# A change to a kernel

A Trainium2 kernel in raw Bass. Each change is traced through the code before it is run; then its result is given, and at the end why.

## The inputs

The reference program's inputs, by name, type and shape:

~~~text
r_ds_input: float32 [2048, 13]
r_sp_input: int32 [2048, 26]
L0_rec_emb_tables: float32 [26, 12500, 32]
L0_rec_lin_tables: float32 [26, 12500, 1]
L0_rec_lin_w: float32 [1, 13]
L0_rec_lin_b: float32 [1]
L0_rec_w1: float32 [256, 45]
L0_rec_b1: float32 [256]
L0_rec_w2: float32 [128, 256]
L0_rec_b2: float32 [128]
L0_rec_fw: float32 [1, 128]
L0_rec_fb: float32 [1]
~~~

## The kernel

This version passes the check below. Lines that stand in the diff are not repeated here, as marked.

~~~python
import concourse.bass as bass
from concourse import mybir
from contextlib import ExitStack
def build_deep_fm(nc, dense_rows, sparse, cols, table, tabs, w1x, w2t, b2c, fwc, wlx, out):
    fp32 = mybir.dt.float32
    bf16 = mybir.dt.bfloat16
    fp16 = mybir.dt.float16
    f32r = mybir.dt.float32r
    i32 = mybir.dt.int32
    ALU = mybir.AluOpType
# ... lines 11 to 17 stand in the diff
    W = table.shape[1]
    E = W - 1
    H1 = w1x.shape[1]
# ... lines 21 to 27 stand in the diff
    assert tabs.shape[2] == TW
# ... lines 29 to 67 stand in the diff
    ctx = ExitStack()
    with ctx:
        def sb(name, shape, dt=fp32):
            return ctx.enter_context(nc.sbuf_tensor(name, shape, dt))
        def pb(name, shape, dt=fp32):
            return ctx.enter_context(nc.psum_tensor(name, shape, dt))
        def sem(name):
            return ctx.enter_context(nc.semaphore(name))
        field_base = sb("field_base", [P, F], i32)
# ... lines 77 to 86 stand in the diff
        col_chunk = sb("col_chunk", [R, P], i32)
        col_code = sb("col_code", [R, 2, P], fp16)
        codes = [sb(f"codes{k}", [P, 2, N], fp16) for k in range(3)]
        distance = sb("distance", [P, ACT_GATES, N], bf16)
        gates = sb("gates", [P, SLOTS, N], f32r)
        key_i = sb("key_i", [P, 2, CHUNKS], i32)
        key_of = sb("key_of", [P, CHUNKS])
        minus_key = sb("minus_key", [P, CHUNKS])
        one = sb("one", [P, 1])
        part_i = sb("part_i", [P, 1], i32)
        sub_i = sb("sub_i", [P, 1], i32)
        sub_id = sb("sub_id", [P, 1])
        stage = sb("stage", [P, TW])
        high = [sb(f"high{k}", [P, CHUNKS, PARTS, M], f32r) for k in range(2)]
        low = [sb(f"low{k}", [P, CHUNKS, PARTS, M], f32r) for k in range(2)]
# ... lines 102 to 108 stand in the diff
        w2_sb = sb("w2_sb", [P, HC, H2])
# ... lines 110 to 129 stand in the diff
        made_ident = sem("made_ident")
        consts_made = sem("consts_made")
        fold_step = sem("fold_step")
        idx_step = sem("idx_step")
        idx_set = sem("idx_set")
# ... lines 135 to 140 stand in the diff
        act_gates = sem("act_gates")
        gates_used = sem("gates_used")
        picked = sem("picked")
        summed = sem("summed")
        picked_squared = sem("picked_squared")
        sq_summed = sem("sq_summed")
        gathered = [sem(f"gathered{k}") for k in range(RING)]
        gathered_end = sem("gathered_end")
        squared = sem("squared")
        reduced = sem("reduced")
        folded = sem("folded")
        sums_squared = sem("sums_squared")
        lin_copied = sem("lin_copied")
        x_made = sem("x_made")
        h1_done = sem("h1_done")
        h1_made = sem("h1_made")
        h2_done = sem("h2_done")
# ... lines 158 to 180 stand in the diff
                src = codes_dram[:, f * TILES + b * TB:f * TILES + (b + 1) * TB, :].rearrange("q t p -> q (t p)")
                sp.dma_start(codes[j % 3][:, :, :], src.unsqueeze(0).broadcast_to([P, 2, N])
                             ).then_inc(codes_in[j % 3], 16)
# ... lines 184 to 202 stand in the diff
            pool.iota(part_i[:, :], pattern=[[0, 1]], base=0, channel_multiplier=1).then_inc(made_ids, 1)
            pool.iota(key_i[:, 0, :], pattern=[[P, CHUNKS]], base=0, channel_multiplier=1).then_inc(made_ids, 1)
            pool.iota(key_i[:, 1, :], pattern=[[-P, CHUNKS]], base=0, channel_multiplier=-1).then_inc(made_ids, 1)
            pool.memset(ident[:, :], 0.0).then_inc(made_ident, 1)
            pool.wait_ge(made_ident, 1)
            pool.affine_select(out=ident[:, :], in_=ident[:, :], compare_op=ALU.not_equal, fill=1.0,
                               base=0, pattern=[[-1, P]], channel_multiplier=1).then_inc(made_ident, 1)
            for t in range(TILES):
                if t < 2:
                    pool.wait_ge(idx_set, t + 1)
# ... lines 213 to 220 stand in the diff
                    ).then_inc(gathered_end if t == LAST and g >= SPLIT else gathered[t % RING], 16)
        @block.vector
        def _(dve):
            def table_rows(step, t0, t1):
                c = slice(t0 * F, t1 * F)
                nc.vector.tensor_scalar(idx_wrap[:, c], idx_raw[:, c], 0, CATS, ALU.is_lt,
                                        ALU.mult).then_inc(idx_step, 1)
                dve.wait_ge(idx_step, step + 1)
                nc.vector.scalar_tensor_tensor(idx_wrap[:, c], idx_raw[:, c], CATS - 1, idx_wrap[:, c], ALU.min,
                                               ALU.add).then_inc(idx_step, 1)
                dve.wait_ge(idx_step, step + 2)
                nc.vector.scalar_tensor_tensor(
# ... lines 233 to 251 stand in the diff
                into = acc[:, b, :, :] if f == 0 else cand[j % 2][0:M, :, :]
                dve.wait_ge(gates_used, (j + 1) * CHUNKS)
                nc.vector.scalar_tensor_tensor(
                    into, codes[j % 3][0:M, SUB, :].unsqueeze(1).broadcast_to([M, PARTS, N]), sub_id[0:M, 0:1],
                    cand[j % 2][0:M, :, :], ALU.is_equal, ALU.mult).then_inc(picked, 1)
                if f > 0:
                    dve.wait_ge(picked, j + 1)
                    nc.vector.tensor_tensor(acc[:, b, :, :], acc[:, b, :, :], cand[j % 2][0:M, :, :],
                                            ALU.add).then_inc(summed, 1)
            def add_squares(j):
                f, b = JOBS[j]
                dve.wait_ge(picked_squared, j + 1)
                if f > 0:
# ... lines 265 to 289 stand in the diff
            nc.vector.scalar_tensor_tensor(col_wrap[:, :], col_raw[:, :], CATS - 1, col_wrap[:, :], ALU.min,
                                           ALU.add).then_inc(col_step, 1)
            dve.wait_ge(col_step, 2)
            nc.vector.tensor_scalar(col_raw[:, :], col_wrap[:, :], 0, None, ALU.max).then_inc(col_step, 1)
            dve.wait_ge(col_step, 3)
            nc.vector.tensor_scalar(col_hi[:, :], col_raw[:, :], 7, None, ALU.arith_shift_right).then_inc(col_step, 1)
            nc.vector.tensor_scalar(col_wrap[:, :], col_raw[:, :], P - 1, None, ALU.bitwise_and).then_inc(col_step, 1)
            dve.wait_ge(col_step, 5)
            nc.vector.tensor_scalar(col_raw[:, :], col_hi[:, :], 373, None, ALU.mult).then_inc(col_step, 1)
            dve.wait_ge(col_step, 6)
            nc.vector.tensor_scalar(col_chunk[:, :], col_raw[:, :], 12, None, ALU.arith_shift_right).then_inc(col_step, 1)
            dve.wait_ge(col_step, 7)
            nc.vector.scalar_tensor_tensor(col_code[:, KEY, :], col_chunk[:, :], P, col_wrap[:, :], ALU.mult,
# ... lines 303 to 377 stand in the diff
                    act.wait_ge(picked, j + 1)
                    nc.scalar.activation(sq_acc[:, b, :, :], acc[:, b, :, :], ACT.Square).then_inc(picked_squared, 1)
                else:
                    act.wait_ge(summed, j + 1 - BLOCKS)
                    nc.scalar.activation(cand[j % 2][0:M, :, :], cand[j % 2][0:M, :, :], ACT.Square).then_inc(picked_squared, 1)
            def square_rows(t, at, f0, f1):
                if at >= 1:
                    act.wait_ge(reduced, 2 * at)
                nc.scalar.activation(
                    squares[:, f0 * E:f1 * E].rearrange("p (f e) -> p f e", e=E),
                    rows[t % RING][:, f0 * W:f1 * W].rearrange("p (f w) -> p f w", w=W)[:, :, 0:E],
                    ACT.Square).then_inc(squared, 1)
# ... lines 390 to 398 stand in the diff
                nc.scalar.activation(h1[:, c, w], (H1A, H1B)[c][m][:, w], ACT.Relu).then_inc(h1_made, 1)
            def relu2(m):
                w = COLS[m]
                act.wait_ge(h2_done, m + 1)
# ... lines 403 to 479 stand in the diff
                f, b = JOBS[j]
                g = j * CHUNKS + k
                if k < DVE_GATES:
# ... lines 483 to 522 stand in the diff
            def layer2(m):
                w = COLS[m]
                pe.wait_ge(h1_made, m * HC + HC)
                for k in range(HC):
                    last = nc.tensor.matmul(H2P[m][:, w], w2_sb[:, k, :], h1[:, k, w], start=(k == 0), stop=(k == HC - 1))
                last.then_inc(h2_done, 1)
            def layer3(m):
                w = COLS[m]
                c = slice(BLOCK[m] * N + w.start, BLOCK[m] * N + w.stop)
# ... lines 532 to 537 stand in the diff
                elif j >= BLOCKS + 2:
                    pe.wait_ge(sq_summed, j - 1 - BLOCKS)
                for k in range(CHUNKS):
                    chunk(j, k)
                    if (j, k) in STEPS:
# ... lines 543 to 553 stand in the diff
                            layer3(m)
                        else:
# ... lines 556 to 579 stand in the diff
    import concourse.bacc as bacc
    from concourse.bass_utils import run_bass_kernel_spmd
    ds, sp, emb, lin, lin_w, lin_b, w1, b1, w2, b2, fw, fb = (np.asarray(a) for a in (
        r_ds_input, r_sp_input, L0_rec_emb_tables, L0_rec_lin_tables, L0_rec_lin_w, L0_rec_lin_b,
        L0_rec_w1, L0_rec_b1, L0_rec_w2, L0_rec_b2, L0_rec_fw, L0_rec_fb))
    B = sp.shape[0]
    F, C, E = emb.shape
    H1, H2 = w1.shape[0], w2.shape[0]
    P, M = 128, 7
    J, PARTS, CHUNKS = 11, 3, 9
    zero = np.zeros((1, H1), w1.dtype)
    one = np.ones((1, 1), w1.dtype)
    both = np.concatenate([emb, lin], axis=2)
    def by_lo(a):
        m, c, w = a.shape
        a = np.concatenate([a, np.zeros((m, CHUNKS * J * P - c, w), a.dtype)], axis=1)
        a = a.reshape(m, CHUNKS, J, P, PARTS, w // PARTS).transpose(0, 3, 1, 4, 2, 5)
        a = a.reshape(m, P, CHUNKS, PARTS, J * (w // PARTS))
        a = np.concatenate([a, np.zeros((m, P, CHUNKS, PARTS, 1), a.dtype)], axis=4)
        return np.ascontiguousarray(a).reshape(m, P, CHUNKS * PARTS * (J * (w // PARTS) + 1))
    arrays = {
        "dense_rows": np.concatenate([np.ascontiguousarray(ds.T), np.ones((2, B), ds.dtype)], axis=0),
        "sparse": np.ascontiguousarray(sp.reshape(B // P, P, F).transpose(1, 0, 2)).reshape(P, (B // P) * F),
# ... lines 603 to 613 stand in the diff
           for n, a in arrays.items()]
    out = nc.dram_tensor("out", (ds.shape[0], 1), mybir.dt.float32, kind="ExternalOutput").ap()
    build_deep_fm(nc, *aps, out)
    return run_bass_kernel_spmd(nc, [arrays], core_ids=[0]).results[0]["out"]
~~~

## The check

Each version is built for the chip and then run in the instruction-level simulator with its race detector on. The run must end, and the outputs must be finite and agree with the reference within bounds. A version can fail by a data race, a semaphore race, a deadlock, NaN or inf, wrong values, a read of memory that it has not written, or a refusal by the build. The simulator fills memory that was never written with NaN and refuses most reads of bytes that still belong to an earlier tile. The race detector takes semaphore waits and drains, with what follows from them, as order. Queue order serves between TensorE's matmuls and transposes, except in the row-tile case below; on another engine it does not order a compute instruction's write after an earlier compute instruction's read, whatever the distance. It also counts as data races, when nothing orders them, two engines on one PSUM bank and 32-partition quadrant, reads included; two matmuls from different row tiles of one tiling mode into one bank and quadrant; and two Pool instructions in which different Q7 cores both read or both write the same 16 partitions, the cores being counted from each operand's start partition. A wait on an engine's compute instruction covers its earlier compute instructions. Most reads of SBUF or PSUM bytes last written under another tensor's name are refused, padding included.

## Change 1, to the kernel above

~~~diff
--- before.py
+++ after.py
@@ -11,7 +11,7 @@
     ACT = mybir.ActivationFunctionType
     AX = mybir.AxisListType
     P = 128
-    X, B = dense_rows.shape[0] + 33, dense_rows.shape[1]
+    X, B = w1x.shape[0], dense_rows.shape[1]
     TILES = B // P
     F = sparse.shape[1] // TILES
     CATS = table.shape[0] // F
@@ -21,7 +21,6 @@
     H2 = w2t.shape[1]
     HC = H1 // P
     MMF = tabs.shape[0]
-    GF = F - MMF
     J, PARTS, CW, CHUNKS = 11, 3, 11, 9
     M = J * CW + 1
     TW = CHUNKS * PARTS * M
@@ -29,39 +28,42 @@
     TB = 4
     N = TB * P
     BLOCKS = TILES // TB
+    PEF = [MMF - 1, MMF - 1, MMF, MMF]
+    GF = [F - PEF[t // TB] for t in range(TILES)]
+    GMAX = max(GF)
+    SQ, SUM, BOTH = slice(0, E), slice(E, 2 * E), slice(E, E + W)
+    LIN = slice(2 * E, 2 * E + 1)
+    V = E + W
     RING = 3
     SLOTS = 18
     R = MMF * TILES
-    DVE_GATES = 5
+    DVE_GATES = 4
     ACT_GATES = CHUNKS - DVE_GATES
     FIRST_ACT = 2
     PIECES = 3
     PC = CHUNKS // PIECES
+    CS = PARTS * M
+    def casts_until(f, k):
+        return k + 1 if f == 0 else CHUNKS + (f - 1) * PIECES + k // PC + 1
     KEY, SUB = range(2)
-    JOBS = [(f, b) for f in range(MMF - 2) for b in range(BLOCKS)]
-    FULL = len(JOBS)
-    JOBS += [(MMF - 2, 0), (MMF - 2, 1), (MMF - 1, 0), (MMF - 1, 1),
-             (MMF - 2, 2), (MMF - 1, 2), (MMF - 2, 3), (MMF - 1, 3)]
+    JOBS = [(f, b) for f in range(MMF) for b in range(BLOCKS) if f < PEF[b]]
     NJ = len(JOBS)
-    LAST_OF = [JOBS.index((MMF - 1, b)) for b in range(BLOCKS)]
-    CASTS = {}
-    for f in range(1, MMF - 1):
-        for g in range(PIECES):
-            CASTS[(f - 1) * BLOCKS + g] = [(f, g)]
-    CASTS[FULL] = [(MMF - 1, 0), (MMF - 1, 1)]
-    CASTS[FULL + 1] = [(MMF - 1, 2)]
-    TILE_AT = {}
-    for t in range(12):
-        TILE_AT[2 * t + 2] = t
-    TILE_AT[25], TILE_AT[26], TILE_AT[27] = 12, 13, 14
+    FIRST_OF = [min(j for j, (g, b) in enumerate(JOBS) if g == f) for f in range(MMF)]
+    LAST_OF = [JOBS.index((PEF[b] - 1, b)) for b in range(BLOCKS)]
+    CASTS = {FIRST_OF[f - 1] + g: (f, g) for f in range(1, MMF) for g in range(PIECES)}
+    TILE_AT = {2 * t + 2: t for t in range(11)}
+    TILE_AT[23], TILE_AT[24], TILE_AT[25] = 11, 12, 13
     LAST = TILES - 1
-    SPLIT = GF - 4
+    SPLIT = GF[LAST] - 3
+    def gathered_until(t):
+        return 16 * sum(GF[u] for u in range(t % RING, t + 1, RING))
     F1, F2, L1A, L1B, L2, L3 = range(6)
-    J0 = FULL + 4
-    STEPS = {(J0, 0): (0, F1), (J0, 4): (0, F2), (J0, 7): (0, L1A), (J0 + 1, 0): (0, L1B), (J0 + 1, 2): (0, L2),
-             (J0 + 1, 4): (0, L3), (J0 + 1, 6): (1, F1), (J0 + 2, 0): (1, F2), (J0 + 2, 2): (1, L1A),
-             (J0 + 2, 4): (1, L1B), (J0 + 2, 6): (1, L2), (J0 + 2, 8): (1, L3), (J0 + 3, 0): (2, F1),
-             (J0 + 3, 2): (2, F2), (J0 + 3, 4): (2, L1A), (J0 + 3, 6): (2, L1B), (J0 + 3, 8): (2, L2)}
+    A0, A1 = LAST_OF[0] + 2, LAST_OF[0] + 3
+    STEPS = {(A0, 0): (0, F1), (A0, 2): (0, F2), (A0, 5): (0, L1A), (A0, 7): (0, L1B),
+             (A1, 0): (0, L2), (A1, 2): (0, L3), (A1, 4): (1, F1), (A1, 6): (1, F2),
+             (A1 + 1, 0): (1, L1A), (A1 + 1, 2): (1, L1B), (A1 + 1, 4): (1, L2), (A1 + 1, 6): (1, L3),
+             (NJ - 1, 6): (2, F1), (NJ - 1, 8): (2, F2)}
+    assert A1 + 1 == NJ - 2
     COLS = [slice(0, N)] * 3 + [slice(0, N - P), slice(N - P, N)]
     BLOCK = [0, 1, 2, 3, 3]
     codes_dram = nc.dram_tensor("codes_dram", (2, R, P), fp16).ap()
@@ -77,10 +79,9 @@
         idx_raw = sb("idx_raw", [P, TILES * F], i32)
         idx_wrap = sb("idx_wrap", [P, TILES * F], i32)
         row_idx = sb("row_idx", [P, TILES * F], i32)
-        rows = [sb(f"rows{k}", [P, GF * W]) for k in range(RING)]
-        squares = sb("squares", [P, GF * E])
-        g_sum = sb("g_sum", [P, TILES + 1, W])
-        g_sq = sb("g_sq", [P, TILES + 1, E])
+        rows = [sb(f"rows{k}", [P, GMAX * W]) for k in range(RING)]
+        squares = sb("squares", [P, GMAX * E])
+        sums = sb("sums", [P, TILES + 1, V])
         col_raw = sb("col_raw", [R, P], i32)
         col_wrap = sb("col_wrap", [R, P], i32)
         col_hi = sb("col_hi", [R, P], i32)
@@ -102,7 +103,9 @@
         acc = sb("acc", [M, BLOCKS, PARTS, N])
         sq_acc = sb("sq_acc", [M, BLOCKS, PARTS, N])
         ident = sb("ident", [P, P])
-        fold = sb("fold", [P, PARTS, W])
+        ident16 = sb("ident16", [P, P], fp16)
+        fold = sb("fold", [P, PARTS, V])
+        fold_sq = sb("fold_sq", [P, PARTS, E + 1])
         fold_part = sb("fold_part", [P, CW])
         xT = sb("xT", [X, B])
         w1_sb = sb("w1_sb", [X, H1])
@@ -110,20 +113,23 @@
         b2_sb = sb("b2_sb", [H2, 1])
         fw_sb = sb("fw_sb", [H2, 1])
         wl_sb = sb("wl_sb", [X, 1])
-        h1 = stage[:, 0:HC * N].rearrange("p (c n) -> p c n", n=N)
-        h2 = stage[:, HC * N:(HC + 1) * N]
-        sum_sq = stage[0:E, (HC + 1) * N:(HC + 2) * N]
-        y = stage[0:1, (HC + 2) * N:(HC + 2) * N + B] if TW >= (HC + 2) * N + B else sb("y", [1, B])
+        h1 = sb("h1", [P, HC, N])
+        h2 = sb("h2", [P, N])
+        sum_sq = sb("sum_sq", [2 * E, N])
+        y = sb("y", [1, 2, N])
         cand = [pb(f"cand{k}", [P, PARTS, N]) for k in range(2)]
         bank_a = pb("bank_a", [P, N])
         bank_b = pb("bank_b", [P, N])
-        SUM_BANK = [bank_b] * 3 + [bank_a] * 2
-        H1A, H1B, H2P, YP = ([bank_b] * 3 + [cand[k][:, q, :]] * 2 for k, q in ((0, 0), (0, 1), (0, 2), (1, 0)))
+        TOTAL = [bank_b, bank_b, bank_b, bank_a, cand[0][:, 1, :]]
+        H1A = [bank_b, bank_b, cand[0][:, 0, :], cand[1][:, 0, :], cand[1][:, 0, :]]
+        H1B = [bank_b, bank_b, cand[0][:, 1, :], cand[1][:, 1, :], cand[1][:, 1, :]]
+        H2P = [bank_b, bank_b, cand[0][:, 2, :], cand[1][:, 2, :], cand[1][:, 2, :]]
+        YP = [bank_b, bank_b, bank_b, cand[0][:, 0, :], cand[0][:, 2, :]]
         idx_in = sem("idx_in")
         cols_in = sem("cols_in")
         weights_in = sem("weights_in")
         stage_in = sem("stage_in")
-        first_in = [sem(f"first_in{g}") for g in range(PIECES)]
+        first_in = [sem(f"first_in{c}") for c in range(CHUNKS)]
         codes_out = sem("codes_out")
         codes_in = [sem(f"codes_in{k}") for k in range(3)]
         made_ids = sem("made_ids")
@@ -135,6 +141,7 @@
         col_step = sem("col_step")
         high_made = sem("high_made")
         low_made = sem("low_made")
+        key_spread = sem("key_spread")
         key_copied = sem("key_copied")
         distance_made = sem("distance_made")
         dve_gates = sem("dve_gates")
@@ -158,23 +165,22 @@
         h2_made = sem("h2_made")
         y_done = sem("y_done")
         y_made = sem("y_made")
-        stored = sem("stored")
+        stored = [sem(f"stored{k}") for k in range(2)]
         block = ctx.enter_context(nc.Block())
         @block.sync
         def _(sp):
             sp.dma_start(idx_raw[:, :], sparse).then_inc(idx_in, 16)
             sp.dma_start(col_raw[:, :], cols).then_inc(cols_in, 16)
-            S = TW // PIECES
-            for g in range(PIECES):
-                sp.dma_start(stage[:, g * S:(g + 1) * S], tabs[0, :, g * S:(g + 1) * S]).then_inc(first_in[g], 16)
-            sp.dma_start(xT[W:X, :], dense_rows).then_inc(weights_in, 16)
+            for c in range(CHUNKS):
+                sp.dma_start(stage[:, c * CS:(c + 1) * CS], tabs[0, :, c * CS:(c + 1) * CS]).then_inc(first_in[c], 16)
+            sp.wait_ge(col_step, 9)
+            sp.dma_start(codes_dram.rearrange("q r p -> r q p"), col_code[:, :, :]).then_inc(codes_out, 16)
+            sp.dma_start(xT[V:X, :], dense_rows).then_inc(weights_in, 16)
             sp.dma_start(w1_sb[:, :], w1x).then_inc(weights_in, 16)
             sp.dma_start(w2_sb[:, :, :], w2t.rearrange("(c p) n -> p c n", p=P)).then_inc(weights_in, 16)
             sp.dma_start(b2_sb[:, :], b2c).then_inc(weights_in, 16)
             sp.dma_start(fw_sb[:, :], fwc).then_inc(weights_in, 16)
             sp.dma_start(wl_sb[:, :], wlx).then_inc(weights_in, 16)
-            sp.wait_ge(col_step, 9)
-            sp.dma_start(codes_dram.rearrange("q r p -> r q p"), col_code[:, :, :]).then_inc(codes_out, 16)
             sp.wait_ge(codes_out, 16)
             def load_codes(j):
                 f, b = JOBS[j]
@@ -184,19 +190,17 @@
             for j in range(3):
                 load_codes(j)
             for f in range(1, MMF):
-                sp.wait_ge(low_made, f * PIECES)
+                sp.wait_ge(low_made, casts_until(f - 1, CHUNKS - 1))
                 sp.dma_start(stage[:, :], tabs[f, :, :]).then_inc(stage_in, 16)
-                for j in range((f - 1) * BLOCKS + 3, min(f * BLOCKS + 3, NJ)):
+                for j in range(FIRST_OF[f - 1] + 3, min(FIRST_OF[f] + 3, NJ)):
                     sp.wait_ge(picked, j - 2)
                     load_codes(j)
-            for j in range((MMF - 1) * BLOCKS + 3, NJ):
-                sp.wait_ge(picked, j - 2)
-                load_codes(j)
             for m in range(BLOCKS + 1):
                 sp.wait_ge(y_made, m + 1)
                 c = slice(BLOCK[m] * N + COLS[m].start, BLOCK[m] * N + COLS[m].stop)
-                sp.dma_start(out[c, :].rearrange("n o -> o n"), y[:, c]).then_inc(stored, 16)
-            sp.wait_ge(stored, 16 * (BLOCKS + 1))
+                sp.dma_start(out[c, :].rearrange("n o -> o n"), y[:, m % 2, COLS[m]]).then_inc(stored[m % 2], 16)
+            sp.wait_ge(stored[0], 16 * 3)
+            sp.wait_ge(stored[1], 16 * 2)
         @block.gpsimd
         def _(pool):
             pool.iota(field_base[:, :], pattern=[[CATS, F]], base=0, channel_multiplier=0).then_inc(made_ids, 1)
@@ -213,8 +217,8 @@
                 if t >= RING:
                     pool.wait_ge(reduced, 2 * (t - RING + 1))
                 pool.nop(nofuse=True)
-                for g in range(GF):
-                    at = t * F + MMF + g
+                for g in range(GF[t]):
+                    at = t * F + F - GF[t] + g
                     pool.indirect_dma_start(
                         out=rows[t % RING][:, g * W:(g + 1) * W], out_offset=None, in_=table[:, :],
                         in_offset=bass.IndirectOffsetOnAxis(ap=row_idx[:, at:at + 1], axis=0),
@@ -233,19 +237,21 @@
                     row_idx[:, c].rearrange("p (t f) -> p t f", f=F), idx_wrap[:, c].rearrange("p (t f) -> p t f", f=F),
                     0, field_base[:, :].unsqueeze(1).broadcast_to([P, t1 - t0, F]), ALU.max, ALU.add).then_inc(idx_set, 1)
             def make_gates(j, k0, k1):
-                dve.wait_ge(key_copied, j + 1)
+                if j == 0:
+                    dve.wait_ge(key_spread, 1)
+                else:
+                    dve.wait_ge(key_copied, j)
                 for k in range(k0, k1):
                     g = j * CHUNKS + k
                     if g >= SLOTS:
                         dve.wait_ge(gates_used, g - SLOTS + 1)
                     nc.vector.tensor_scalar(gates[:, g % SLOTS, :], bank_a[:, :], key_of[:, k:k + 1], None,
                                             ALU.is_equal).then_inc(dve_gates, 1)
-            def low_piece(f, g):
-                dve.wait_ge(high_made, f * PIECES + g + 1)
-                c = slice(g * PC, (g + 1) * PC)
-                s = slice(g * PC * PARTS * M, (g + 1) * PC * PARTS * M)
-                nc.vector.tensor_tensor(low[f % 2][:, c, :, :].rearrange("p c q m -> p (c q m)"), stage[:, s],
-                                        high[f % 2][:, c, :, :].rearrange("p c q m -> p (c q m)"),
+            def low_piece(f, c0, c1):
+                dve.wait_ge(high_made, casts_until(f, c1 - 1))
+                nc.vector.tensor_tensor(low[f % 2][:, c0:c1, :, :].rearrange("p c q m -> p (c q m)"),
+                                        stage[:, c0 * CS:c1 * CS],
+                                        high[f % 2][:, c0:c1, :, :].rearrange("p c q m -> p (c q m)"),
                                         ALU.subtract).then_inc(low_made, 1)
             def pick(j):
                 f, b = JOBS[j]
@@ -265,25 +271,21 @@
                     nc.vector.tensor_tensor(sq_acc[:, b, :, :], sq_acc[:, b, :, :], cand[j % 2][0:M, :, :],
                                             ALU.add).then_inc(sq_summed, 1)
             def sum_rows(t, at, f0, f1):
-                nc.vector.tensor_reduce(g_sum[:, at, :], rows[t % RING][:, f0 * W:f1 * W]
+                nc.vector.tensor_reduce(sums[:, at, BOTH], rows[t % RING][:, f0 * W:f1 * W]
                                         .rearrange("p (f w) -> p w f", w=W), AX.X, ALU.add).then_inc(reduced, 1)
                 dve.wait_ge(squared, at + 1)
-                nc.vector.tensor_reduce(g_sq[:, at, :], squares[:, f0 * E:f1 * E]
+                nc.vector.tensor_reduce(sums[:, at, SQ], squares[:, f0 * E:f1 * E]
                                         .rearrange("p (f e) -> p e f", e=E), AX.X, ALU.add).then_inc(reduced, 1)
             def make_x(m):
                 w = COLS[m]
                 c = slice(BLOCK[m] * N + w.start, BLOCK[m] * N + w.stop)
                 dve.wait_ge(sums_squared, m + 1)
-                dve.wait_ge(folded, 2 * m + 2)
-                nc.vector.tensor_tensor(xT[0:E, c], sum_sq[:, w], bank_b[0:E, w], ALU.subtract).then_inc(x_made, 1)
+                nc.vector.tensor_tensor(xT[SUM, c], sum_sq[SUM, w], TOTAL[m][SQ, w], ALU.subtract).then_inc(x_made, 1)
             dve.wait_ge(idx_in, 16)
             dve.wait_ge(made_ids, 1)
             table_rows(0, 0, 1)
-            nc.vector.memset(one[:, :], 1.0).then_inc(consts_made, 1)
-            dve.wait_ge(made_ids, 4)
-            nc.vector.tensor_copy(key_of[:, :], key_i[:, 0, :]).then_inc(consts_made, 1)
-            nc.vector.tensor_copy(minus_key[:, :], key_i[:, 1, :]).then_inc(consts_made, 1)
-            nc.vector.tensor_scalar(sub_i[:, :], part_i[:, :], 373, None, ALU.mult).then_inc(consts_made, 1)
+            dve.wait_ge(made_ident, 2)
+            nc.vector.tensor_copy(ident16[:, :], ident[:, :]).then_inc(consts_made, 1)
             dve.wait_ge(cols_in, 16)
             nc.vector.tensor_scalar(col_wrap[:, :], col_raw[:, :], 0, CATS, ALU.is_lt, ALU.mult).then_inc(col_step, 1)
             dve.wait_ge(col_step, 1)
@@ -303,75 +305,89 @@
                                            ALU.add).then_inc(col_step, 1)
             nc.vector.scalar_tensor_tensor(col_code[:, SUB, :], col_chunk[:, :], -J, col_hi[:, :], ALU.mult,
                                            ALU.add).then_inc(col_step, 1)
+            dve.wait_ge(made_ids, 4)
+            nc.vector.tensor_copy(key_of[:, :], key_i[:, 0, :]).then_inc(consts_made, 1)
+            nc.vector.tensor_copy(minus_key[:, :], key_i[:, 1, :]).then_inc(consts_made, 1)
+            nc.vector.memset(one[:, :], 1.0).then_inc(consts_made, 1)
+            dve.wait_ge(consts_made, 4)
+            for k in range(CHUNKS):
+                low_piece(0, k, k + 1)
+                if k < DVE_GATES:
+                    make_gates(0, k, k + 1)
             table_rows(2, 1, TILES)
-            dve.wait_ge(consts_made, 4)
+            nc.vector.tensor_scalar(sub_i[:, :], part_i[:, :], 373, None, ALU.mult).then_inc(consts_made, 1)
+            dve.wait_ge(consts_made, 5)
             nc.vector.tensor_scalar(sub_i[:, :], sub_i[:, :], 12, None, ALU.arith_shift_right).then_inc(consts_made, 1)
-            dve.wait_ge(consts_made, 5)
+            dve.wait_ge(consts_made, 6)
             nc.vector.tensor_copy(sub_id[:, :], sub_i[:, :]).then_inc(consts_made, 1)
+            make_gates(1, 0, DVE_GATES)
             nc.vector.memset(fold[:, :, :], 0.0).then_inc(fold_step, 1)
-            dve.wait_ge(made_ident, 2)
+            nc.vector.memset(fold_sq[:, :, :], 0.0).then_inc(fold_step, 1)
             nc.vector.tensor_reduce(fold_part[:, :], ident[:, 0:J * CW].rearrange("p (s j) -> p j s", j=CW), AX.X,
                                     ALU.add).then_inc(fold_step, 1)
-            dve.wait_ge(fold_step, 2)
+            dve.wait_ge(fold_step, 3)
             for q in range(PARTS):
-                nc.vector.tensor_copy(fold[:, q, q * CW:(q + 1) * CW], fold_part[:, :]).then_inc(fold_step, 1)
-            dve.wait_ge(consts_made, 6)
-            low_piece(0, 0)
-            make_gates(0, 0, DVE_GATES)
-            low_piece(0, 1)
-            low_piece(0, 2)
-            make_gates(1, 0, DVE_GATES)
+                nc.vector.tensor_copy(fold[:, q, E + q * CW:E + (q + 1) * CW], fold_part[:, :]).then_inc(fold_step, 1)
+                nc.vector.tensor_copy(fold_sq[:, q, q * CW:(q + 1) * CW], fold_part[:, :]).then_inc(fold_step, 1)
+            nc.vector.memset(xT[SQ, :], 0.0).then_inc(fold_step, 1)
             dve.wait_ge(weights_in, 16 * 6)
-            nc.vector.tensor_scalar(w1_sb[0:E, :], w1_sb[0:E, :], 0.5, None, ALU.mult).then_inc(fold_step, 1)
+            nc.vector.tensor_scalar(w1_sb[SUM, :], w1_sb[SUM, :], 0.5, None, ALU.mult).then_inc(fold_step, 1)
+            dve.wait_ge(consts_made, 7)
             for j in range(NJ):
                 pick(j)
-                if j in (J0 + 1, J0 + 2):
-                    make_x(j - J0)
                 if j + 2 < NJ:
                     make_gates(j + 2, 0, 2)
                 add_squares(j)
                 if j + 2 < NJ:
                     make_gates(j + 2, 2, DVE_GATES)
-                for f, g in CASTS.get(j, ()):
-                    low_piece(f, g)
-                if j == J0 - 1:
-                    make_x(0)
+                if j in CASTS:
+                    f, g = CASTS[j]
+                    low_piece(f, g * PC, (g + 1) * PC)
+                if j == NJ - 1:
+                    make_x(2)
                 if j in TILE_AT:
                     t = TILE_AT[j]
-                    dve.wait_ge(gathered[t % RING], (t // RING + 1) * 16 * GF)
-                    sum_rows(t, t, 0, GF)
-            make_x(BLOCKS - 1)
-            dve.wait_ge(gathered[LAST % RING], (LAST // RING) * 16 * GF + 16 * SPLIT)
+                    dve.wait_ge(gathered[t % RING], gathered_until(t))
+                    sum_rows(t, t, 0, GF[t])
+                if j == A0 - 1:
+                    make_x(0)
+                if j == A1 - 1:
+                    make_x(1)
+            dve.wait_ge(gathered[(LAST - 1) % RING], gathered_until(LAST - 1))
+            sum_rows(LAST - 1, LAST - 1, 0, GF[LAST - 1])
+            make_x(3)
+            dve.wait_ge(gathered[LAST % RING], gathered_until(LAST) - 16 * (GF[LAST] - SPLIT))
             sum_rows(LAST, LAST, 0, SPLIT)
-            dve.wait_ge(gathered_end, 16 * (GF - SPLIT))
-            sum_rows(LAST, LAST + 1, SPLIT, GF)
+            dve.wait_ge(gathered_end, 16 * (GF[LAST] - SPLIT))
+            sum_rows(LAST, LAST + 1, SPLIT, GF[LAST])
             make_x(BLOCKS)
         @block.scalar
         def _(act):
-            def high_piece(f, g):
-                c = slice(g * PC, (g + 1) * PC)
-                s = slice(g * PC * PARTS * M, (g + 1) * PC * PARTS * M)
-                nc.scalar.copy(high[f % 2][:, c, :, :].rearrange("p c q m -> p (c q m)"), stage[:, s]
-                               ).then_inc(high_made, 1)
+            def high_piece(f, c0, c1):
+                nc.scalar.copy(high[f % 2][:, c0:c1, :, :].rearrange("p c q m -> p (c q m)"),
+                               stage[:, c0 * CS:c1 * CS]).then_inc(high_made, 1)
             def copy_keys(j):
                 act.wait_ge(codes_in[j % 3], 16 * (j // 3 + 1))
-                if j >= 1:
-                    act.wait_ge(dve_gates, j * DVE_GATES)
+                act.wait_ge(dve_gates, j * DVE_GATES)
                 nc.scalar.copy(bank_a[:, :], codes[j % 3][:, KEY, :]).then_inc(key_copied, 1)
+            def measure(j, k):
+                c = DVE_GATES + k
+                keys = bank_b[:, :] if j == 0 else codes[j % 3][:, KEY, :]
+                nc.scalar.activation(distance[:, k, :], keys, ACT.Square,
+                                     bias=minus_key[:, c:c + 1]).then_inc(distance_made, 1)
+            def clip(j, k):
+                g = j * CHUNKS + DVE_GATES + k
+                act.wait_ge(distance_made, j * ACT_GATES + k + 1)
+                if g >= SLOTS:
+                    act.wait_ge(gates_used, g - SLOTS + 1)
+                nc.scalar.activation(gates[:, g % SLOTS, :], distance[:, k, :], ACT.Relu, bias=one[:, 0:1],
+                                     scale=-1.0).then_inc(act_gates, 1)
             def make_gates(j, k0, k1):
-                if j >= 1:
-                    act.wait_ge(act_gates, (j - 1) * ACT_GATES + k1)
+                act.wait_ge(act_gates, (j - 1) * ACT_GATES + k1)
                 for k in range(k0, k1):
-                    c = DVE_GATES + k
-                    nc.scalar.activation(distance[:, k, :], codes[j % 3][:, KEY, :], ACT.Square,
-                                         bias=minus_key[:, c:c + 1]).then_inc(distance_made, 1)
-                act.wait_ge(distance_made, j * ACT_GATES + k1)
+                    measure(j, k)
                 for k in range(k0, k1):
-                    g = j * CHUNKS + DVE_GATES + k
-                    if g >= SLOTS:
-                        act.wait_ge(gates_used, g - SLOTS + 1)
-                    nc.scalar.activation(gates[:, g % SLOTS, :], distance[:, k, :], ACT.Relu, bias=one[:, 0:1],
-                                         scale=-1.0).then_inc(act_gates, 1)
+                    clip(j, k)
             def square_picked(j):
                 f, b = JOBS[j]
                 if f == 0:
@@ -390,9 +406,9 @@
             def square_sums(m):
                 w = COLS[m]
                 c = slice(BLOCK[m] * N + w.start, BLOCK[m] * N + w.stop)
-                act.wait_ge(folded, 2 * m + 1)
-                nc.scalar.activation(sum_sq[:, w], SUM_BANK[m][0:E, w], ACT.Square).then_inc(sums_squared, 1)
-                nc.scalar.copy(xT[E:W, c], SUM_BANK[m][E:W, w]).then_inc(lin_copied, 1)
+                act.wait_ge(folded, m + 1)
+                nc.scalar.activation(sum_sq[SUM, w], TOTAL[m][SUM, w], ACT.Square).then_inc(sums_squared, 1)
+                nc.scalar.copy(xT[LIN, c], TOTAL[m][LIN, w]).then_inc(lin_copied, 1)
             def relu1(m, c):
                 w = COLS[m]
                 act.wait_ge(h1_done, m * HC + c + 1)
@@ -403,77 +419,82 @@
                 nc.scalar.activation(h2[:, w], H2P[m][:, w], ACT.Relu, bias=b2_sb[:, 0:1]).then_inc(h2_made, 1)
             def sigmoid(m):
                 w = COLS[m]
-                c = slice(BLOCK[m] * N + w.start, BLOCK[m] * N + w.stop)
                 act.wait_ge(y_done, m + 1)
-                nc.scalar.activation(y[:, c], YP[m][0:1, w], ACT.Sigmoid).then_inc(y_made, 1)
-            act.wait_ge(first_in[0], 16)
-            high_piece(0, 0)
-            act.wait_ge(first_in[1], 16)
-            high_piece(0, 1)
-            act.wait_ge(first_in[2], 16)
-            high_piece(0, 2)
-            act.wait_ge(consts_made, 6)
-            copy_keys(0)
-            make_gates(0, 0, ACT_GATES)
+                if m >= 2:
+                    act.wait_ge(stored[m % 2], 16 * (m // 2))
+                nc.scalar.activation(y[:, m % 2, w], YP[m][0:1, w], ACT.Sigmoid).then_inc(y_made, 1)
+            for c in range(CHUNKS):
+                act.wait_ge(first_in[c], 16)
+                if c == DVE_GATES:
+                    act.wait_ge(consts_made, 4)
+                    act.wait_ge(key_spread, 2)
+                if c >= DVE_GATES:
+                    measure(0, c - DVE_GATES)
+                high_piece(0, c, c + 1)
+                if c >= DVE_GATES:
+                    clip(0, c - DVE_GATES)
             copy_keys(1)
             make_gates(1, 0, ACT_GATES)
             act.wait_ge(weights_in, 16 * 6)
+            def square_tile(t):
+                act.wait_ge(gathered[t % RING], gathered_until(t))
+                square_rows(t, t, 0, GF[t])
             for j in range(NJ):
+                if j == A0:
+                    relu1(0, 1)
                 if j + 2 < NJ:
                     copy_keys(j + 2)
                     make_gates(j + 2, 0, FIRST_ACT)
-                if j == J0:
-                    relu1(0, 1)
+                if j == A1:
+                    relu1(1, 0)
                 square_picked(j)
-                if j in (J0 - 1, J0 + 2):
-                    square_sums(0 if j == J0 - 1 else 2)
-                if j == J0:
+                if j == A0:
                     relu2(0)
-                if j == J0 + 1:
-                    relu1(1, 0)
+                if j == A1:
+                    relu1(1, 1)
                 if j + 2 < NJ:
                     make_gates(j + 2, FIRST_ACT, ACT_GATES)
-                for f, g in CASTS.get(j, ()):
+                if j in CASTS:
+                    f, g = CASTS[j]
                     if g == 0:
                         act.wait_ge(stage_in, 16 * f)
                         if f >= 2:
-                            act.wait_ge(gates_used, (f - 1) * BLOCKS * CHUNKS)
-                    high_piece(f, g)
-                if j == J0:
+                            act.wait_ge(gates_used, FIRST_OF[f - 1] * CHUNKS)
+                    high_piece(f, g * PC, (g + 1) * PC)
+                if j == A0 - 1:
+                    square_sums(0)
+                if j == A0:
                     sigmoid(0)
-                if j == J0 + 1:
-                    relu1(1, 1)
+                if j == A1:
                     relu2(1)
-                if j == J0 + 2:
-                    relu1(2, 0)
-                    relu1(2, 1)
                 if j in TILE_AT:
-                    t = TILE_AT[j]
-                    act.wait_ge(gathered[t % RING], (t // RING + 1) * 16 * GF)
-                    square_rows(t, t, 0, GF)
-                if j == J0 - 1:
+                    square_tile(TILE_AT[j])
+                if j == A0 - 1:
                     relu1(0, 0)
-                if j == J0:
+                if j == A0:
                     square_sums(1)
-                if j == J0 + 1:
+                if j == A1:
                     sigmoid(1)
-                if j == J0 + 2:
-                    relu2(2)
+            square_sums(2)
+            relu1(2, 0)
+            relu1(2, 1)
+            relu2(2)
             sigmoid(2)
-            square_sums(BLOCKS - 1)
-            relu1(BLOCKS - 1, 0)
-            relu1(BLOCKS - 1, 1)
-            relu2(BLOCKS - 1)
-            sigmoid(BLOCKS - 1)
-            act.wait_ge(gathered[LAST % RING], (LAST // RING) * 16 * GF + 16 * SPLIT)
+            square_tile(LAST - 1)
+            square_sums(3)
+            relu1(3, 0)
+            relu1(3, 1)
+            relu2(3)
+            sigmoid(3)
+            act.wait_ge(gathered[LAST % RING], gathered_until(LAST) - 16 * (GF[LAST] - SPLIT))
             square_rows(LAST, LAST, 0, SPLIT)
-            act.wait_ge(gathered_end, 16 * (GF - SPLIT))
-            square_rows(LAST, LAST + 1, SPLIT, GF)
-            square_sums(BLOCKS)
-            relu1(BLOCKS, 0)
-            relu1(BLOCKS, 1)
-            relu2(BLOCKS)
-            sigmoid(BLOCKS)
+            act.wait_ge(gathered_end, 16 * (GF[LAST] - SPLIT))
+            square_rows(LAST, LAST + 1, SPLIT, GF[LAST])
+            square_sums(4)
+            relu1(4, 0)
+            relu1(4, 1)
+            relu2(4)
+            sigmoid(4)
         @block.tensor
         def _(pe):
             def chunk(j, k):
@@ -483,40 +504,36 @@
                     pe.wait_ge(dve_gates, j * DVE_GATES + k + 1)
                 else:
                     pe.wait_ge(act_gates, j * ACT_GATES + (k - DVE_GATES) + 1)
-                if b == 0 and k % PC == 0:
-                    pe.wait_ge(low_made, f * PIECES + k // PC + 1)
+                if j == FIRST_OF[f] and (f == 0 or k % PC == 0):
+                    pe.wait_ge(low_made, casts_until(f, k))
                 for q in range(PARTS):
                     for s, part in enumerate((high, low)):
                         last = nc.tensor.matmul(cand[j % 2][0:M, q, :], part[f % 2][:, k, q, :], gates[:, g % SLOTS, :],
                                                 start=(k == 0 and s == 0), stop=(k == CHUNKS - 1 and s == 1))
                 last.then_inc(gates_used, 1)
-            def fold_sum(m, tiles):
-                b, w, bank = BLOCK[m], COLS[m], SUM_BANK[m]
+            def fold_sums(m):
+                b, w = BLOCK[m], COLS[m]
+                pe.wait_ge(summed, LAST_OF[b] + 1 - BLOCKS)
                 for q in range(PARTS):
-                    nc.tensor.matmul(bank[0:W, w], fold[0:M, q, :], acc[:, b, q, w], start=(q == 0), stop=False)
-                pe.wait_ge(reduced, 2 * (tiles[-1] + 1) - 1)
-                fold_tiles(bank, g_sum, W, tiles).then_inc(folded, 1)
-            def fold_sq(m, tiles):
+                    nc.tensor.matmul(TOTAL[m][0:V, w], fold[0:M, q, :], acc[:, b, q, w], start=(q == 0), stop=False)
+            def fold_squares(m):
                 b, w = BLOCK[m], COLS[m]
-                if m < BLOCKS:
-                    pe.wait_ge(lin_copied, m + 1)
-                    pe.wait_ge(y_made, m)
+                pe.wait_ge(sq_summed, LAST_OF[b] + 1 - BLOCKS)
                 for q in range(PARTS):
-                    nc.tensor.matmul(bank_b[0:E, w], fold[0:M, q, 0:E], sq_acc[:, b, q, w], start=(q == 0), stop=False)
-                pe.wait_ge(reduced, 2 * (tiles[-1] + 1))
-                fold_tiles(bank_b, g_sq, E, tiles).then_inc(folded, 1)
-            def fold_tiles(bank, sums, width, tiles):
+                    nc.tensor.matmul(TOTAL[m][SQ, w], fold_sq[0:M, q, 0:E], sq_acc[:, b, q, w], start=False, stop=False)
+            def turn_sums(m, tiles):
                 for at in tiles:
                     t = min(at, LAST) % TB
-                    last = nc.tensor.matmul(bank[0:width, t * P:(t + 1) * P], sums[:, at, :], ident[:, :],
+                    pe.wait_ge(reduced, 2 * at + 2)
+                    last = nc.tensor.matmul(TOTAL[m][0:V, t * P:(t + 1) * P], sums[:, at, :], ident[:, :],
                                             start=False, stop=(at == tiles[-1]))
-                return last
+                last.then_inc(folded, 1)
             def layer1(m, k):
                 w = COLS[m]
                 c = slice(BLOCK[m] * N + w.start, BLOCK[m] * N + w.stop)
                 pe.wait_ge(lin_copied, m + 1)
                 pe.wait_ge(x_made, m + 1)
-                if k == 1 and m < BLOCKS - 1:
+                if k == 1 and m < 2:
                     pe.wait_ge(h1_made, m * HC + 1)
                 nc.tensor.matmul((H1A, H1B)[k][m][:, w], w1_sb[:, k * P:(k + 1) * P], xT[:, c], start=True,
                                  stop=True).then_inc(h1_done, 1)
@@ -532,6 +549,13 @@
                 pe.wait_ge(h2_made, m + 1)
                 nc.tensor.matmul(YP[m][0:1, w], wl_sb[:, :], xT[:, c], start=True, stop=False)
                 nc.tensor.matmul(YP[m][0:1, w], fw_sb[:, :], h2[:, w], start=False, stop=True).then_inc(y_done, 1)
+            pe.wait_ge(consts_made, 1)
+            pe.wait_ge(col_step, 9)
+            for bank in (bank_a, bank_b):
+                for t in range(TB):
+                    last = nc.tensor.matmul(bank[:, t * P:(t + 1) * P], ident16[0:TB, t:t + 1].broadcast_to([TB, P]),
+                                            col_code[0:TB, KEY, :], start=True, stop=True)
+                last.then_inc(key_spread, 1)
             for j in range(NJ):
                 if 2 <= j < BLOCKS + 2:
                     pe.wait_ge(picked, j - 1)
@@ -543,11 +567,10 @@
                         m, step = STEPS[j, k]
                         if step == F1:
                             pe.wait_ge(y_made, m)
-                            pe.wait_ge(summed, LAST_OF[m] + 1 - BLOCKS)
-                            fold_sum(m, list(range(m * TB, (m + 1) * TB)))
+                            fold_sums(m)
                         elif step == F2:
-                            pe.wait_ge(sq_summed, LAST_OF[m] + 1 - BLOCKS)
-                            fold_sq(m, list(range(m * TB, (m + 1) * TB)))
+                            fold_squares(m)
+                            turn_sums(m, range(m * TB, (m + 1) * TB))
                         elif step == L2:
                             layer2(m)
                         elif step == L3:
@@ -556,24 +579,25 @@
                             layer1(m, step - L1A)
                 if j == 0:
                     pe.wait_ge(weights_in, 16 * 6)
-                    pe.wait_ge(fold_step, 6)
+                    pe.wait_ge(fold_step, 11)
+            layer1(2, 0)
+            layer1(2, 1)
+            fold_sums(3)
+            layer2(2)
+            fold_squares(3)
             layer3(2)
-            b = BLOCKS - 1
-            pe.wait_ge(summed, NJ - BLOCKS)
-            fold_sum(b, list(range(b * TB, LAST)))
-            pe.wait_ge(sq_summed, NJ - BLOCKS)
-            fold_sq(b, list(range(b * TB, LAST)))
-            layer1(b, 0)
-            layer1(b, 1)
-            layer2(b)
-            layer3(b)
-            fold_sum(BLOCKS, [LAST, LAST + 1])
-            fold_sq(BLOCKS, [LAST, LAST + 1])
-            layer1(BLOCKS, 0)
-            layer1(BLOCKS, 1)
-            layer2(BLOCKS)
-            pe.wait_ge(y_made, BLOCKS)
-            layer3(BLOCKS)
+            turn_sums(3, range(LAST - 3, LAST))
+            fold_sums(4)
+            fold_squares(4)
+            layer1(3, 0)
+            layer1(3, 1)
+            layer2(3)
+            layer3(3)
+            turn_sums(4, [LAST, LAST + 1])
+            layer1(4, 0)
+            layer1(4, 1)
+            layer2(4)
+            layer3(4)
 def kernel(r_ds_input, r_sp_input, L0_rec_emb_tables, L0_rec_lin_tables, L0_rec_lin_w, L0_rec_lin_b,
            L0_rec_w1, L0_rec_b1, L0_rec_w2, L0_rec_b2, L0_rec_fw, L0_rec_fb):
     import numpy as np
@@ -603,11 +627,11 @@
         "cols": np.ascontiguousarray(sp[:, :M].T).reshape(M * (B // P), P),
         "table": both.reshape(F * C, E + 1),
         "tabs": by_lo(both[:M]),
-        "w1x": np.concatenate([w1.T[:E], zero, w1.T[E:], b1.reshape(1, H1), zero], axis=0),
+        "w1x": np.concatenate([np.zeros((E, H1), w1.dtype), w1.T[:E], zero, w1.T[E:], b1.reshape(1, H1), zero], axis=0),
         "w2t": np.ascontiguousarray(w2.T),
         "b2c": b2.reshape(H2, 1),
         "fwc": fw.reshape(H2, 1),
-        "wlx": np.concatenate([zero.reshape(H1, 1)[:E], one, lin_w.T, lin_b.reshape(1, 1), fb.reshape(1, 1)], axis=0),
+        "wlx": np.concatenate([np.zeros((2 * E, 1), w1.dtype), one, lin_w.T, lin_b.reshape(1, 1), fb.reshape(1, 1)], axis=0),
     }
     nc = bacc.Bacc("TRN2", target_bir_lowering=False, num_devices=1)
     aps = [nc.dram_tensor(n, a.shape, mybir.dt.from_np(a.dtype), kind="ExternalInput").ap()
~~~

### Trace

1. Hunks in order.
 - Constants: `PEF`, a per-tile list `GF`, `GMAX`, `V = E + W`, `DVE_GATES` 5 to 4, rebuilt `JOBS`, `CASTS`, `TILE_AT`, `STEPS`.
 - Buffers: `sums` replaces `g_sum`/`g_sq`. `ident16` and `fold_sq` are new. `h1`, `h2`, `sum_sq` leave `stage`.
 - PSUM: `TOTAL`, `H1A`, `H1B`, `H2P`, `YP` move among `bank_a`, `bank_b`, `cand`.
 - Semaphores: nine `first_in`, `key_spread`, two `stored`.
 - Sync: per-chunk first loads, codes written earlier, ring of two `y` rows.
 - Pool: `GF[t]` gathers.
 - Vector: job 0 gates wait on `key_spread`; chunked casts; new order for the constants; `make_x` at partitions 32 to 63.
 - Scalar: `copy_keys(0)` goes; `measure` and `clip` are split; new tail.
 - Tensor: key spreading at the start, combined folds, new tail.
 - Host: `w1x` and `wlx` gain E zero rows.

2. Sizes. PARTS*CW = 33 gives W = 33, E = 32, V = 65. The host takes seven table fields, so MMF = 7. Taking 16 tiles and F = 26 as working sizes, `PEF` = [6,6,7,7], and `GF` is 20 for tiles 0 to 7 and 19 afterwards. `JOBS` has 24 + 2 = 26 entries. `FIRST_OF` = [0,4,8,12,16,20,24] and `LAST_OF` = [20,21,24,25]. A0 = 22, A1 = 23, and the assertion 24 = NJ-2 holds.

3. Space. Large terms: indices 4992, rows 7920, squares 2560, sums 4420, cols 2048 + 512, codes 6144, distance 5120, gates 36864, stage 13176, high/low 52704, acc and sq_acc 49152. Then ident, ident16 and folds about 1988, xT 8192, w1/w2 2048, h1 4096, h2 2048, sum_sq 2048, y 4096, and field and key arrays 248. The sum is 210376, and small [P,1] tensors add a few hundred at most. The Trainium skill gives about 208 KiB = 212992 usable, so this fits by roughly 2 KiB.

4. Sync codes. Does the f loop load every job? For f = 1 it loads 3 to 6; for f = 6 it loads 23 to 25. All 26 are covered. `casts_until(0, 8)` = 9 and `casts_until(1, 8)` = 12 match nine first casts and three later ones. Stage is overwritten only after those `low_made` counts, each of which also follows the high read.

5. Key spread. PE waits `consts_made` 1, first raised by the `ident16` copy, and `col_step` 9, raised by the SUB code. Codes for job 0 are rows 0 to 3 of `col_code`, and the stationary column t of the identity picks row t. Each of four matmuls fills 128 columns; keys below 1152 are exact in fp16. `start=True` clears bits without clearing the neighbours' data. `key_spread` is 1 after `bank_a` and 2 after `bank_b`; DVE waits 1 and ACT waits 2, so their banks differ from the one PE may still write.

6. Constants. `consts_made` goes ident16 1, key_of 2, minus_key 3, one 4, sub_i 5, shift 6, sub_id 7. The waits 4, 5, 6, 7 match. `fold_step` goes 2 memsets, 1 reduce, 6 copies, xT memset 10, w1 scaling 11, and PE waits 11.

7. Gates. DVE makes slots 0 to 3 from `bank_a`; ACT makes 4 to 8 through `bank_b`. `copy_keys(1)` waits `dve_gates` 4 before overwriting `bank_a`, and raises `key_copied` to 1, which `make_gates(1)` wants. At j = 25 DVE wants `key_copied` 25, the 25th copy. The chain is closed.

8. What waits left with `copy_keys(0)`? It held `act.wait_ge(codes_in[0], 16)`. DVE never waits on `codes_in` itself; `pick(j)` reads `codes[j % 3][0:M, SUB, :]` after only `dve.wait_ge(gates_used, (j + 1) * CHUNKS)`. Formerly ACT's codes wait led to `key_copied`, then gates, then `gates_used`.

9. Who now orders the load of `codes[0]` before `pick(0)`? Gates 0 to 8 come from `bank_a` and `bank_b`, filled from SBUF `col_code` and not from the DMA destination. `gates_used` 9 therefore carries no `codes_in[0]`. Other DVE waits before `pick(0)`: `weights_in` 96 concerns DMAs issued before `load_codes(0)`, and `key_copied` 1 comes from `copy_keys(1)`, which waits `codes_in[1]` 16. That is the next DMA, on its own semaphore.

10. Does `codes_in[1]` reaching 16 imply that `codes[0]` landed, both being on SP's queue? The Trainium skill's DMA page says completion is not FIFO per issuing engine, and that only the full 16 means all data landed. Both loads run concurrently, so no. The first wait on `codes_in[0]` is in `copy_keys(3)`, for 32, at ACT j = 1, after `square_picked(0)` has waited for `picked` 1. It cannot order `pick(0)`.

11. `load_codes(3)` writes the same buffer after `picked` 1; because `pick(0)` does not carry the first load's completion, those two DMA writes are unordered as well. Jobs 1 and 2 still get `copy_keys(1)` and `copy_keys(2)`, so only job 0 is exposed.

12. Folds. `fold_sums` writes 65 partitions, start at q = 0, with zero columns 0 to 31; `fold_squares` adds with start False on set bits, onto zeros. `turn_sums` waits `reduced` 2*at+2: 24 for tile 11, summed at j = 23. `TOTAL[m][SQ]` against `sum_sq[SUM]` is one PSUM and one SBUF input, which is legal.

13. Tail. `layer1(2)` writes `cand[0]` after `x_made` 3, which follows `add_squares(24)` on DVE. `cand[1]` for m = 3 follows `x_made` 4, after `add_squares(25)`. `TOTAL[4]` shares `cand[0][:, 1]` with `H1B[2]`, read before `h2_made` 3, which `layer3(2)` awaited. For `y`, m = 4 waits `stored[0]` 32, two stores. These close.

14. Cycles. At j = 23 ACT waits in `relu1(1, 0)` for (24, 0); job 24's gates were made at j = 22 on both engines, so PE gets there. F1 at (25, 6) wants `y_made` 2, fed by L3 at (24, 6). No loop appears.

15. Forecast: the riskiest access is DVE's `pick(0)` read of `codes[0]` against its DMA write; no line supplies an order. In time the load probably lands first, so values would look right, leaving the detector to report a data race. The remaining doubt is whether the detector credits queue order between the two SP loads.

Verdict before the run: it fails with a data race (chance of passing: 17 in 100).

### Result

The version passed the check. It also gave the right result on a Trainium2 chip.

## Why change 1 passed

A near version failed with a semaphore race:

~~~text
SemaphoreRace: Activation (I-2519) waits for semaphore $152 stored >= 16, which can be met by SP (I-134) (incremented it to 16) and also by SP (I-136) (incremented it to 32): on hardware the wait may pass after either.
~~~

From that version to this one:

~~~diff
--- before.py
+++ after.py
@@ -166,5 +166,5 @@
         y_done = sem("y_done")
         y_made = sem("y_made")
-        stored = sem("stored")
+        stored = [sem(f"stored{k}") for k in range(2)]
         block = ctx.enter_context(nc.Block())
         @block.sync
@@ -199,6 +199,7 @@
                 sp.wait_ge(y_made, m + 1)
                 c = slice(BLOCK[m] * N + COLS[m].start, BLOCK[m] * N + COLS[m].stop)
-                sp.dma_start(out[c, :].rearrange("n o -> o n"), y[:, m % 2, COLS[m]]).then_inc(stored, 16)
-            sp.wait_ge(stored, 16 * (BLOCKS + 1))
+                sp.dma_start(out[c, :].rearrange("n o -> o n"), y[:, m % 2, COLS[m]]).then_inc(stored[m % 2], 16)
+            sp.wait_ge(stored[0], 16 * 3)
+            sp.wait_ge(stored[1], 16 * 2)
         @block.gpsimd
         def _(pool):
@@ -421,5 +422,5 @@
                 act.wait_ge(y_done, m + 1)
                 if m >= 2:
-                    act.wait_ge(stored, 16 * (m - 1))
+                    act.wait_ge(stored[m % 2], 16 * (m // 2))
                 nc.scalar.activation(y[:, m % 2, w], YP[m][0:1, w], ACT.Sigmoid).then_inc(y_made, 1)
             for c in range(CHUNKS):
~~~

The weakest visible spot is the ring of two `y` rows. `sigmoid` for m = 2, 3 and 4 overwrites a row that an earlier store reads. It first executes `act.wait_ge(stored[m % 2], 16 * (m // 2))`, giving `stored[0]` 16, `stored[1]` 16 and `stored[0]` 32. The next store on the same semaphore waits for `y_made`, which that very `sigmoid` raises, so no later increment can satisfy the wait.

In the near version both rows shared `stored`. At m = 2, `16 * (m - 1)` is 16, while stores 0 and 1 may both be in flight. The message names exactly this: two SP increments, to 16 and to 32, can each meet `stored >= 16`. It is a race because the increment to 32 is ordered neither after the wait nor after the increment to 16. The Trainium skill's DMA page gives the chip side: two in-flight DMAs sharing a semaphore can fill each other's count.

`pick(0)` reads `codes[0]` without a wait on `codes_in[0]`. Before it, `make_gates(1, 0, DVE_GATES)` waits for `key_copied` 1, hence `codes_in[1]` 16. Both loads are issued by SP in order with 128 partitions outermost, likely all 16 engines. By that page, each engine's increment lands only after its earlier writes, so `codes[0]` has landed too. That the detector credits this order is inferred from the pass.

The trace in hindsight. Step 10 went wrong. It took "completion is not FIFO per issuing engine" as settling the matter and answered "Both loads run concurrently, so no". The page's counterexample is a later k = 1 DMA after an earlier k = 16 one. Here `load_codes(0)` and `load_codes(1)` have one shape, `[P, 2, N]`, and every engine that counts toward `codes_in[1]` likely carries its share of `codes[0]` first. Comparing k for the two loads with the strongly ordered increment would have closed the suspicion.

Step 11 falls with it: once `pick(0)` follows the first load, `picked` 1 orders `load_codes(3)` after it. Step 15 ranked an order that exists as missing.

Step 13 dismissed `y` with "m = 4 waits `stored[0]` 32, two stores". The count is right, but it never asked whether another increment, ordered neither after the wait nor after the increments it counts, could meet each wait, which is the near version's fault. Steps 2 and 3 recount correctly, 210376 bytes included.

To carry over. When a change drops a wait on one DMA but keeps one on a later DMA from the same queue, compare which SDMA engines each uses before calling it unordered. When stores rotate over buffers, check for every wait that no other in-flight store can supply its count, unless that store's increment is ordered after the wait or after the increments the wait counts.
